# A change to a kernel

A Trainium2 kernel in raw Bass. Each change is traced through the code before it is run; then its result is given, and at the end why.

## The inputs

The reference program's inputs, by name, type and shape:

~~~text
L0_attn_u: float32 [8, 256, 128]
L0_attn_W_in1: float32 [644, 128]
L0_attn_A_log: float32 [4]
L0_attn_conv_w: float32 [384, 384, 4]
L0_attn_conv_b: float32 [384]
L0_attn_prelu_a: float32 []
L0_attn_W_in2: float32 [256, 128]
L0_attn_W_in3: float32 [128, 256]
L0_attn_ln_g: float32 [256]
L0_attn_ln_b: float32 [256]
L0_ffn_wq: float32 [128, 128]
L0_ffn_wk: float32 [128, 128]
L0_ffn_wv: float32 [128, 128]
L0_ffn_wo: float32 [128, 128]
L0_ffn_w_router: float32 [128, 8]
L0_ffn_wg: float32 [8, 128, 384]
L0_ffn_wu: float32 [8, 128, 384]
L0_ffn_wd: float32 [8, 384, 128]
L0_ffn_g1: float32 [128]
L0_ffn_g2: float32 [128]
L0_c: float32 [8, 128]
L0_wmod: float32 [128, 768]
~~~

## The kernel

This version passes the check below. Parts that the changes do not touch are left out, as marked.

~~~python
import concourse.bass as bass
from concourse import mybir
from contextlib import ExitStack
F = mybir.dt.float32
R = mybir.dt.float32r
U32 = mybir.dt.uint32
I32 = mybir.dt.int32
ALU = mybir.AluOpType
ACT = mybir.ActivationFunctionType
B, L, D = 8, 256, 128
T = L // 128
DI = 2 * D
NS = 64
NH = 4
HP = DI // NH
CH = DI + 2 * NS
CB = CH // 128
KS = 4
AH, AD = 16, 8
NG = 4
NJ = AH // NG
MROW = 3 * AD
E, HID = 8, 384
HB = HID // 128
LN_EPS, RMS_EPS = 1e-5, 1e-6
NEG = -1e30
GA, SBM, CBM, GB = range(4)
DMA = 16
RW = D + 2
CAP = B * L
# ... lines 31 to 37 stand in the diff
    def __init__(self, sem, per, back=0):
        self.sem, self.per, self.credit = sem, per, per * back
    def at(self, b, n):
        return b * self.per + (self.credit + n)
def apart(eng, parted):
    eng.sem_inc(parted, 1)
def steps_of(b, n, size=1):
    return slice(b * size, b * size + n) if isinstance(b, int) else bass.ds(b * size, n)
PACKS = (
    (("cT", B), ("wmod", 6 * D)),
    (("const", 640), ("wdtT", NH), ("w2T", DI), ("w1", CB * D), ("alog", NH), ("convb", CB), ("prelu", 1)),
    (("lng", 2), ("lnb", 2), ("g1", 1), ("g2", 1), ("wr", E), ("wqkv", 3 * D), ("wo", D), ("w3T", 2 * D),
     ("rope", 2 * T * AD), ("tables", sum(w for _, w in TABLES))),
)
def adaln_block(nc, x, packs, convw, wg, wu, wd, out, xs, yt):
    top = ExitStack()
    with top:
        def sb(name, shape, dt=F, ctx=top):
            return ctx.enter_context(nc.sbuf_tensor(name, shape, dt))
        X = sb("X", [128, B * T, D])
        MB = sb("MB", [128, B, 4, D])
        def parts(tile, pack):
            part, at = {}, 0
            for name, width in pack:
                part[name] = tile[:, at:at + width]
                at += width
            return part
        PACK = [sb(f"PACK{i}", [128, sum(w for _, w in pack)]) for i, pack in enumerate(PACKS[1:], 1)]
        part = {**parts(PACK[0], PACKS[1]), **parts(PACK[1], PACKS[2])}
        CONST, W1, ALOG = (part[n] for n in ("const", "w1", "alog"))
        WDT2 = PACK[0][:, 640:640 + NH + DI]
        CONVB, PRELU, LNG, LNB, G1, G2 = (part[n] for n in ("convb", "prelu", "lng", "lnb", "g1", "g2"))
        WR, WQKV, WO = (part[n] for n in ("wr", "wqkv", "wo"))
        W3 = part["w3T"].rearrange("p (c d) -> p c d", c=2)
        table = parts(part["tables"], TABLES)
        EIOTA, EOFF, THR, BLK = (table[n] for n in ("eiota", "eoff", "thr", "blk"))
        UPTO = table["upto"].rearrange("p (e f) -> p e f", e=E)
        IDS = table["ids"].rearrange("p (n c) -> p n c", c=2)
        ROPE = part["rope"].rearrange("p (i t d) -> p i t d", i=2, t=T)
        IDENT, UP, TRI = CONST[:, 0:128], CONST[:, 128:256], CONST[:, 256:384]
        MASK = CONST[:, 384:640]
        HALF = sb("HALF", [128, 16])
        H2 = sb("H2", [128, B * T, D])
        with ExitStack() as after:
            RAW = [sb(f"RAW{i}", [128, E, HID], ctx=after) for i in range(2)]
        VH = sb("VH", [128, KS, CH], R)
        VL = sb("VL", [128, KS, CH], R)
        HTH = sb("HTH", [128, B, KS - 1 + L], R)
        HTL = sb("HTL", [128, B, KS - 1 + L], R)
        WD = sb("WD", [128, E, HB, D])
        NQ = 4
        XR = [sb(f"XR{p}", [128, T, 2, RW]) for p in range(2)]
# ... lines 90 to 92 left out
        V8, I8 = sb("V8", [128, T, E]), sb("I8", [128, T, E], U32)
        I8F, POSF = sb("I8F", [128, T, 2]), sb("POSF", [128, T * 2])
        S12, PSEL = sb("S12", [128, T, 2, E]), sb("PSEL", [128, T, 2, E])
        CHOSEN, PRIOR, POSB = (sb(n, [128, T, E]) for n in ("CHOSEN", "PRIOR", "POSB"))
        ONES = sb("ONES", [128, 128])
        EMPTY = sb("EMPTY", [128, FILL, RW])
# ... lines 99 to 116 left out
        emptied = top.enter_context(nc.semaphore("emptied"))
        filled = top.enter_context(nc.semaphore("filled"))
# ... lines 119 to 135 left out
        def d_rows(dve, b, p):
            dve.wait_ge(d_root.sem, d_root.at(b, 1))
            if b >= 2:
                dve.wait_ge(sent[p], 2 * T * DMA * (b // 2))
            for t in range(T):
                nc.vector.tensor_scalar(XR[p][:, t, :, 0:D],
                                        H2[:, steps_of(b * 2 + t, 1), :].to_broadcast([128, 2, D]),
# ... lines 143 to 152 left out
            nc.scalar.activation(XFT[:], P[0][:, 0:T * 128], ACT.Copy, scale=G2).then_inc(d_xt_ev.sem, 1)
        LOGITS = P[0][:, T * 128:T * 128 + T * E].rearrange("p (t e) -> p t e", e=E)
        RANKS = P[0][:, T * 128 + T * E:T * 128 + 2 * T * E]
        def d_logits(pe, b):
            pe.wait_ge(d_xt_ev.sem, d_xt_ev.at(b, 1))
            for t in range(T):
                last = pe.matmul(LOGITS[:, t, :], XFT[:, t * 128:(t + 1) * 128], WR, start=True, stop=True)
            last.then_inc(d_lg_ps.sem, 1)
        def d_choose(dve, b):
            def then(n, ins):
                ins.then_inc(d_route.sem, 1)
                dve.wait_ge(d_route.sem, d_route.at(b, n))
            dve.wait_ge(d_lg_ps.sem, d_lg_ps.at(b, 1))
            apart(dve, parted_d)
            nc.vector.max(V8[:, 0, :], LOGITS[:, 0, :])
            then(1, nc.vector.max(V8[:, 1, :], LOGITS[:, 1, :]))
            nc.vector.tensor_tensor(GAPD[:], V8[:, :, 1], V8[:, :, 0], ALU.subtract).then_inc(d_route.sem, 1)
            nc.vector.max_index(I8[:, 0, :], V8[:, 0, :], LOGITS[:, 0, :])
            then(3, nc.vector.max_index(I8[:, 1, :], V8[:, 1, :], LOGITS[:, 1, :]))
            then(4, nc.vector.tensor_copy(I8F[:], I8[:, :, 0:2]))
            then(5, nc.vector.tensor_tensor(S12[:].rearrange("p t c e -> p (t c) e"),
                                            I8F[:].rearrange("p t c -> p (t c)").unsqueeze(2)
                                            .to_broadcast([128, T * 2, E]),
                                            EIOTA.unsqueeze(1).to_broadcast([128, T * 2, E]), ALU.is_equal))
            then(6, nc.vector.tensor_tensor(CHOSEN[:], S12[:, :, 0, :], S12[:, :, 1, :], ALU.add))
            nc.vector.tensor_tensor(PRIOR[:, 1, :], PRIOR[:, 0, :], CHOSEN[:, 0, :], ALU.add
                                    ).then_inc(d_route.sem, 1)
        def d_exponent(act, b):
            act.wait_ge(d_route.sem, d_route.at(b, 2))
            nc.scalar.activation(EXD[:], GAPD[:], ACT.Exp).then_inc(d_exp.sem, 1)
        def d_rank(pe, b):
            pe.wait_ge(d_route.sem, d_route.at(b, 7))
            pe.matmul(RANKS, TRI, CHOSEN[:].rearrange("p t e -> p (t e)"), start=True, stop=False)
            pe.matmul(RANKS, ONES[:], PRIOR[:].rearrange("p t e -> p (t e)"), start=False, stop=True
                      ).then_inc(d_rank_ps.sem, 1)
        def d_place(dve, b, p):
            dve.wait_ge(d_rank_ps.sem, d_rank_ps.at(b, 1))
            dve.wait_ge(d_exp.sem, d_exp.at(b, 1))
            nc.vector.tensor_scalar(WD1[:], EXD[:], 1.0, None, ALU.add)
            nc.vector.tensor_tensor(PRIOR[:, 0, :], PRIOR[:, 1, :], CHOSEN[:, 1, :], ALU.add)
            nc.vector.tensor_tensor(POSB[:], RANKS.rearrange("p (t e) -> p t e", e=E),
                                    EOFF.unsqueeze(1).to_broadcast([128, T, E]), ALU.add
                                    ).then_inc(d_pos.sem, 1)
            dve.wait_ge(d_pos.sem, d_pos.at(b, 1))
            nc.vector.reciprocal(XR[p][:, :, 0, D + 1], WD1[:])
            nc.vector.tensor_tensor(PSEL[:], S12[:], POSB[:].unsqueeze(2).to_broadcast([128, T, 2, E]),
                                    ALU.mult).then_inc(d_pos.sem, 1)
            dve.wait_ge(d_pos.sem, d_pos.at(b, 2))
            nc.vector.tensor_tensor(XR[p][:, :, 1, D + 1], XR[p][:, :, 0, D + 1], EXD[:], ALU.mult)
            nc.vector.tensor_reduce(POSF[:], PSEL[:].rearrange("p t c e -> p (t c) e"),
                                    axis=mybir.AxisListType.X, op=ALU.add).then_inc(d_pos.sem, 1)
# ... lines 204 to 211 stand in the diff
                for c in range(2):
                    n = 2 * t + c
                    nc.gpsimd.indirect_dma_start(
                        out=xs, out_offset=bass.IndirectOffsetOnAxis(ap=POS[p][:, n:n + 1], axis=0),
                        in_=XR[p][:, t, c, :], in_offset=None).then_inc(sent[p], DMA)
        with ExitStack() as kept:
            def ks(name, shape, dt=F):
                return sb(name, shape, dt, kept)
            U2 = ks("U2", [128, B * T, DI])
            DA = ks("DA", [128, B * T, NH])
            ECS = ks("ECS", [128, B * T, NH])
            EDE = ks("EDE", [128, B * T, NH])
            NT = B * T * NH
            DT = ks("DT", [128, NT])
            with ExitStack() as pre:
                def ps(name, shape, dt=F):
                    return sb(name, shape, dt, pre)
                def sem(name):
                    return pre.enter_context(nc.semaphore(name))
                NGRP = B // 2
                PACK0 = ps("PACK0", [128, sum(w for _, w in PACKS[0])])
                part0 = parts(PACK0, PACKS[0])
                CT, WMOD = part0["cT"], part0["wmod"]
                SIL = ps("SIL", [128, B])
                SA, CA = ps("SA", [128, B]), ps("CA", [128, B])
                CW = ps("CW", [128, KS, CB, CH])
                STAT = ps("STAT", [128, B * T, 6])
                MV = ps("MV", [128, B * T, 2])
                VE, RS = ps("VE", [128, B * T]), ps("RS", [128, B * T])
                XN = ps("XN", [128, 4, D])
                HG = [ps(f"HG{p}", [128, 4, 128]) for p in range(2)]
                in_pack = [sem(f"in_pack{i}") for i in range(len(PACKS))]
                in_x = [sem(f"in_x{i}") for i in range(2)]
                in_conv = [sem(f"in_conv{k}") for k in range(KS)]
                half_set = sem("half_set")
                silu_done = sem("silu_done")
                mod_ps = sem("mod_ps")
                mod_col = sem("mod_col")
                mb_ps = sem("mb_ps")
                mb_ev = sem("mb_ev")
                v_ps = sem("v_ps")
                v_hi = sem("v_hi")
                v_lo = sem("v_lo")
                pads = sem("pads")
                stats = sem("stats")
                root = sem("root")
                xn_done = Signal(sem("xn_done"), 1)
                ht_ps = Signal(sem("ht_ps"), 1)
                ht_ev = Signal(sem("ht_ev"), 2, 2)
                ht_hi = Signal(sem("ht_hi"), 1)
                ht_lo = Signal(sem("ht_lo"), 1, 2)
# ... lines 263 to 266 left out
                def _(sp):
                    def load(i):
                        sp.dma_start([PACK0, *PACK][i][:], packs[i]).then_inc(in_pack[i], DMA)
                    load(0)
                    load(1)
                    for k in range(KS):
                        sp.dma_start(CW[:, k], convw[k]).then_inc(in_conv[k], DMA)
                    load(2)
                    sp.wait_ge(in_pack[2], DMA)
                @block.gpsimd
                def _(pool):
                    nc.gpsimd.memset(HALF[:], -0.5).then_inc(half_set, 1)
                    nc.gpsimd.memset(EMPTY[:, :, 0:D], 0.0)
                    nc.gpsimd.memset(EMPTY[:, :, D + 1:RW], 0.0)
                    nc.gpsimd.memset(EMPTY[:, :, D:D + 1], SPARE).then_inc(emptied, 1)
# ... lines 282 to 286 left out
                                                ).then_inc(root, 1)
                    def group(g, p):
                        pool.wait_ge(ht_hi.sem, ht_hi.at(g, 1))
                        now = steps_of(g * 2, 2)
                        nc.gpsimd.tensor_tensor(HTL[:, now, KS - 1:],
                                                HG[p][:].rearrange("p (b t) d -> p b (t d)", t=T),
                                                HTH[:, now, KS - 1:].bitcast(F), ALU.subtract
                                                ).then_inc(ht_lo.sem, 1)
                    pool.sem_inc(ht_lo.sem, ht_lo.credit)
                    with pool.Fori(0, NGRP // 2) as i:
                        group(i * 2, 0)
                        group(i * 2 + 1, 1)
                @block.scalar
                def _(act):
                    for i in range(2):
                        act.dma_start(X[:, 8 * i:8 * i + 8, :], x[:, 8 * i:8 * i + 8, :]
                                      ).then_inc(in_x[i], DMA)
                    act.sem_inc(u2_ev.sem, u2_ev.credit)
                    act.wait_ge(in_pack[0], DMA)
                    nc.scalar.activation(SIL[:], CT, ACT.Silu).then_inc(silu_done, 1)
                    def modulate(b):
                        act.wait_ge(mb_ps, b + 1)
                        nc.scalar.activation(MB[:, b].rearrange("p m d -> p (m d)"), P[5 + b % 2][:], ACT.Copy
                                             ).then_inc(mb_ev, 1)
                    def fold(k):
                        act.wait_ge(v_ps, k + 1)
                        nc.scalar.activation(VH[:, k], P[5 + k % 2][:, 0:CH], ACT.Copy).then_inc(v_hi, 1)
                    fold(0)
                    fold(1)
                    def group(g, p):
                        act.wait_ge(ht_ev.sem, ht_ev.at(g, 2))
                        nc.scalar.activation(HTH[:, steps_of(g * 2, 2), KS - 1:],
                                             HG[p][:].rearrange("p (b t) d -> p b (t d)", t=T), ACT.Copy
                                             ).then_inc(ht_hi.sem, 1)
                        for n in range(4):
                            act.wait_ge(u2_ps.sem, u2_ps.at(g, n + 1))
                            nc.scalar.activation(DT[:, steps_of(g * 4 + n, NH, NH)], P[1 + n][:, 0:NH],
                                                 ACT.Copy)
                            nc.scalar.activation(U2[:, steps_of(g * 4 + n, 1), :]
                                                 .rearrange("p t d -> p (t d)"),
                                                 P[1 + n][:, NH:NH + DI], ACT.Gelu).then_inc(u2_ev.sem, 1)
                    modulate(0)
                    modulate(1)
                    group(0, 0)
                    modulate(2)
                    modulate(3)
                    group(1, 1)
                    for b in range(4, B):
                        modulate(b)
                    fold(2)
# ... lines 337 to 347 stand in the diff
                        for n in range(4):
                            at = steps_of(g * 4 + n, 1)
                            last = nc.vector.tensor_scalar(XN[:, n, :], X[:, at, :], MV[:, at, 0],
                                                           RS[:, at], ALU.subtract, ALU.mult)
                        last.then_inc(xn_done.sem, 1)
                    def fold(k):
                        dve.wait_ge(v_hi, k + 1)
                        nc.vector.tensor_tensor(VL[:, k], P[5 + k % 2][:, 0:CH], VH[:, k].bitcast(F),
                                                ALU.subtract).then_inc(v_lo, 1)
                    def turned(g, p):
                        dve.wait_ge(ht_ps.sem, ht_ps.at(g, 1))
                        dve.wait_ge(u2_ps.sem, u2_ps.at(g - 2, 4))
                        dve.wait_ge(ht_lo.sem, ht_lo.at(g - 2, 1))
                        for n in range(2):
                            nc.vector.tensor_scalar(
                                HG[p][:, 2 * n:2 * n + 2, :].rearrange("p t d -> p (t d)"),
                                P[7 * p][:, n * 256:(n + 1) * 256], CA[:, steps_of(g * 2 + n, 1)],
                                SA[:, steps_of(g * 2 + n, 1)], ALU.mult, ALU.add).then_inc(ht_ev.sem, 1)
                    dve.sem_inc(ht_ev.sem, ht_ev.credit)
                    dve.wait_ge(silu_done, 1)
                    dve.wait_ge(mod_ps, 1)
                    nc.vector.tensor_copy(SA[:], P[3][:, 0:B]).then_inc(mod_col, 1)
                    nc.vector.tensor_scalar(CA[:], P[3][:, B:2 * B], 1.0, None, ALU.add).then_inc(mod_col, 1)
                    for half in range(2):
                        mine = range(half * 8, half * 8 + 8)
                        dve.wait_ge(in_x[half], DMA)
                        for n in mine:
                            last = nc.vector.bn_stats(STAT[:, n, :], X[:, n, :])
                        last.then_inc(stats, 1)
                        dve.wait_ge(stats, 3 * half + 1)
                        for n in mine:
                            last = nc.vector.bn_aggr(MV[:, n, :], STAT[:, n, :])
                        last.then_inc(stats, 1)
                        dve.wait_ge(stats, 3 * half + 2)
                        mine = slice(half * 8, half * 8 + 8)
                        nc.vector.tensor_scalar(VE[:, mine], MV[:, mine, 1], LN_EPS, None, ALU.add
                                                ).then_inc(stats, 1)
                    for t in (HTH, HTL):
                        last = nc.vector.memset(t[:, :, 0:KS - 1].bitcast(F), 0.0)
                    last.then_inc(pads, 1)
                    dve.wait_ge(root, 1)
                    normed(0)
                    fold(0)
                    fold(1)
                    with dve.Fori(0, (NGRP - 2) // 2) as i:
                        turned(i * 2, 0)
                        normed(i * 2 + 1)
                        turned(i * 2 + 1, 1)
                        dve.wait_ge(root, 2)
                        normed(i * 2 + 2)
# ... lines 398 to 403 left out
                def _(pe):
# ... lines 405 to 411 left out
                    pe.wait_ge(in_pack[1], DMA)
# ... lines 413 to 424 left out
                    def modulate(b):
# ... lines 426 to 429 left out
                        pe.matmul(P[5 + b % 2][:], SIL[:, b:b + 1].to_broadcast([128, 128]),
                                  WMOD[:, 2 * D:6 * D], start=True, stop=True).then_inc(mb_ps, 1)
                    def fold(k):
                        pe.wait_ge(in_conv[k], DMA)
# ... lines 434 to 455 left out
            with ExitStack() as main:
# ... lines 457 to 521 left out
                QT = ms("QT", [128, NG, L], R)
                KT = ms("KT", [128, NG, L], R)
                MX = ms("MX", [128, T, NJ, NG])
                MN = ms("MN", [128, T, 2, NJ, NG], R)
                MT = ms("MT", [NJ * 2 * NG, L], R)
                PT = ms("PT", [128, NJ, NG, 3 * 128])
                OV = ms("OV", [128, NJ, L])
                REC = ms("REC", [128, T, AH])
                O = ms("O", [128, T, AH, AD])
                OT = ms("OT", [128, T, D])
                rope_s = signal("rope_s", 2, 1)
                qk_hi = signal("qk_hi", 2)
                qk_lo = signal("qk_lo", 2, 1)
                qkt_ps = signal("qkt_ps", 4, 1)
                qkt_a = signal("qkt_a", 2, 1)
                qkt_d = signal("qkt_d", 2, 1)
                s_ps = signal("s_ps", 12)
                s_max = signal("s_max", 12, 1)
                mn = signal("mn", 2)
                mt_ps = signal("mt_ps", 1, 1)
                mt_ev = signal("mt_ev", 1, 1)
                m_dma = signal("m_dma", 2 * DMA, 1)
                p_ps = signal("p_ps", 12)
                p_ev = signal("p_ev", 12, 1)
                p_sel = signal("p_sel", 8)
                pv_ps = signal("pv_ps", 4, 1)
                ov_ev = signal("ov_ev", 3)
                ov_ps = signal("ov_ps", 2, 1)
                pv_r = signal("pv_r", 2)
                pv_ev = signal("pv_ev", 2, 1)
                ot_ps = signal("ot_ps", 1, 1)
                ot_ev = signal("ot_ev", 1, 1)
                wo_ps = signal("wo_ps", 1, 1)
                SIGN, MAG = ms("SIGN", [128, B, D]), ms("MAG", [128, B, D])
                scratch = PT[:].rearrange("p j g l -> p (j g l)")
                U1, EX, LG, GAP, EQ = (scratch[:, i * NT:(i + 1) * NT] for i in range(5))
                dt_fix = main.enter_context(nc.semaphore("dt_fix"))
                dt_act = main.enter_context(nc.semaphore("dt_act"))
                sums_ps = main.enter_context(nc.semaphore("sums_ps"))
                sums_ev = main.enter_context(nc.semaphore("sums_ev"))
                mod_fix = main.enter_context(nc.semaphore("mod_fix"))
                parted = main.enter_context(nc.semaphore("parted_m"))
                zeroed = main.enter_context(nc.semaphore("zeroed"))
                block = main.enter_context(nc.Block())
                ORDER = {
                    "pe": "Bxt Cqk0 Cqk1 Bseg0 Bcb Cs0 Cs1 Aconv0 Dxt Bseg1 Cs2 Cs3 By0 Bst Cs4 Cs5 Dlg By1 "
                          "Cs6 Cs7 Cs8 Cs9 Drk Cs10 Cs11 Bhn Cm Bw3 Afix Aconv1 Cp0 Cp1 Cpv0 Bhxt Cp2 Cpv1 "
                          "Bqkv0 Bqkv1 Cp3 Cpv2 Cov0 Cov1 Asums Aconv2 Cot Cwo",
                    "act": "Bxt Cqk0 Cqk1 Dsq Bct Adt Bseg0 Dxt Bseg1 Bst Aconv0 Dex Bhn Cm Cp0 Aconv1 Cp1 "
                           "Cpv0 Bsq Bhxt Cp2 Cpv1 Asums Bqkv0 Bqkv1 Cp3 Cpv2 Bv Bsplit Cot Aconv2",
                    "dve": "Afix Cqk0 Cqk1 Bcb Bmod Dve Cs0 Cs1 Dxr Adt Cs2 Cs3 By0 Cs4 Cs5 By1 Drt Cs6 Cs7 "
# ... lines 573 to 579 stand in the diff
                    return lambda b, p: step() if isinstance(b, int) and b == 0 else None
                def rounds(name, eng, steps):
                    for r in range(-1, B + 1):
                        for step in ORDER[name].split():
                            b = r + SHIFT[step[0]]
                            if 0 <= b < B and step in steps and (step[0] != "D" or b < B - 1):
                                steps[step](b, b % 2)
                QKT, SC, MAXT, PR, PV, OVT, OTT, PROJ = 0, 4, 16, (17, 20, 24, 28), (23, 27, 31), 32, 34, 35
                USES = 36
                def c_bank(n):
                    return P[5 + n % 3]
                def freed(b, n):
                    n -= 3
                    if n < 0:
                        b, n = b - 1, n + USES
                    if n >= PROJ:
                        return h2_done.sem, h2_done.at(b, 1)
                    if n >= OTT:
                        return ot_ev.sem, ot_ev.at(b, 1)
                    if n >= OVT:
                        return pv_ev.sem, pv_ev.at(b, n - OVT + 1)
                    if n in PV:
                        return ov_ev.sem, ov_ev.at(b, PV.index(n) + 1)
                    if n >= PR[0]:
                        return p_ev.sem, p_ev.at(b, [at + i for at in PR for i in range(3)].index(n) + 1)
                    if n == MAXT:
                        return mt_ev.sem, mt_ev.at(b, 1)
                    if n >= SC:
                        return s_max.sem, s_max.at(b, n - SC + 1)
                    read = (qkt_a, qkt_d)[n % 2]
                    return read.sem, read.at(b, n // 2 + 1)
                def score_block(n):
                    if n < 4:
                        return n, 0, range(NG)
                    return (n - 4) // 2, 1, range((n % 2) * 2, (n % 2) * 2 + 2)
                @block.tensor
                def _(pe):
                    start(pe, conv_ps, seg_ps, st_ps, y_ps, hnt_ps, w3_ps, qkv_ps, qkt_ps, mt_ps, pv_ps,
                          ov_ps, ot_ps, wo_ps)
                    def conv(c):
                        def step(b, p):
                            pe.wait_ge(conv_ev.sem, conv_ev.at(*((b - 1, 3), (b - 1, 2), (b, 1))[c]))
                            if c == 1:
                                pe.wait_ge(d_pos.sem, d_pos.at(b - 3, 1))
                            for k in range(KS):
                                hi, lo = (w[:, k, c * 128:(c + 1) * 128] for w in (VH, VL))
                                for m, (w, ht) in enumerate(((hi, HTH), (hi, HTL), (lo, HTH))):
                                    last = pe.matmul(
                                        P[(c + 1) % 2][:, 0:L], w,
                                        ht[:, steps_of(b, 1), k:k + L].rearrange("p b l -> p (b l)"),
                                        start=(k + m == 0), stop=(k == KS - 1 and m == 2))
# ... lines 631 to 692 left out
                    def b_w3(b, p):
# ... lines 694 to 738 left out
                    def c_m(b, p):
# ... lines 740 to 746 left out
                    def c_p(j):
                        def step(b, p):
                            if j == 0:
                                pe.wait_ge(m_dma.sem, m_dma.at(b, 2 * DMA))
# ... lines 751 to 812 left out
                    rounds("pe", pe, {"Dxt": d_turn_free, "Dlg": lambda b, p: d_logits(pe, b),
# ... lines 814 to 817 left out
                                "Bst": b_st, "By0": b_y(0), "By1": b_y(1), "Bhn": b_hn, "Bw3": b_w3,
                                "Bhxt": b_hxt, "Bqkv0": b_qkv(0), "Bqkv1": b_qkv(1),
                                "Cqk0": c_qkt(0), "Cqk1": c_qkt(1),
                                **{f"Cs{n}": c_s(n) for n in range(12)}, "Cm": c_m,
# ... lines 822 to 825 left out
                def _(act):
# ... lines 827 to 905 left out
                    def c_m(b, p):
                        act.wait_ge(mt_ps.sem, mt_ps.at(b, 1))
                        act.wait_ge(m_dma.sem, m_dma.at(b - 1, 2 * DMA))
# ... lines 909 to 948 left out
                    rounds("act", act, {"Dsq": lambda b, p: d_square(act, b),
# ... lines 950 to 955 left out
                                 "Bqkv0": b_qkv(0), "Bqkv1": b_qkv(1), "Bv": b_v, "Bsplit": b_split, "Cqk0": c_qkt(0), "Cqk1": c_qkt(1), "Cm": c_m,
# ... lines 957 to 959 left out
                def _(dve):
# ... lines 961 to 972 left out
                    def b_cb(b, p):
# ... lines 974 to 976 left out
                        nc.vector.tensor_tensor(CBS[:], P[3][:, 128:384].rearrange("p (t l) -> p t l", t=T),
                                                TRI.unsqueeze(1).to_broadcast([128, T, 128]), ALU.mult
# ... lines 979 to 984 left out
                    def b_y1(b, p):
                        dve.wait_ge(y_ps.sem, y_ps.at(b, 2))
                        nc.vector.tensor_tensor(
                            OFF[:].rearrange("p (h d) -> p h d", h=NH),
                            P[2][:, DI:2 * DI].rearrange("p (h d) -> p h d", h=NH),
                            ECS[:, steps_of(b * 2 + 1, 1), :].rearrange("p t h -> p (t h)").unsqueeze(2)
                            .to_broadcast([128, NH, HP]), ALU.mult).then_inc(hv.sem, 1)
# ... lines 992 to 1018 left out
                    def b_w3(b, p):
                        now = steps_of(b * 2, 2)
                        gate = MB[:, steps_of(b, 1), GA, :].to_broadcast([128, T, D])
# ... lines 1022 to 1048 left out
                    def b_x2(b, p):
                        scale, shift = (MB[:, steps_of(b, 1), m, :].to_broadcast([128, T, D])
# ... lines 1051 to 1059 left out
                    def b_rope(b, p):
                        dve.wait_ge(qkv_ev.sem, qkv_ev.at(b, 2))
                        dve.wait_ge(qk_lo.sem, qk_lo.at(b - 1, 2))
                        cos, sin = (ROPE[:, i].unsqueeze(2).to_broadcast([128, T, 2 * AH, AD])
# ... lines 1064 to 1096 left out
                    def c_m(b, p):
# ... lines 1098 to 1106 left out
                    def c_ov(t):
                        def step(b, p):
# ... lines 1109 to 1115 left out
                            nc.vector.tensor_tensor(O[:, t].rearrange("p (g j) d -> p g j d", j=NJ),
                                                    o[:, :, :, 0:AD],
                                                    rec.unsqueeze(3).to_broadcast([128, NG, NJ, AD]),
# ... lines 1119 to 1125 left out
                    def a_dt():
# ... lines 1127 to 1147 left out
                        nc.vector.scalar_tensor_tensor(
                            out=DA[:], in0=LG.rearrange("p (t h) -> p t h", h=NH), scalar=-1.0,
                            in1=ALOG.unsqueeze(1).to_broadcast([128, B * T, NH]), op0=ALU.mult,
# ... lines 1151 to 1184 left out
                    rounds("dve", dve, {"Dve": lambda b, p: d_variance(dve, b),
# ... lines 1186 to 1192 left out
                                 "Bw3": b_w3, "Bstat": b_stat, "Bx1": b_x1, "Bx2": b_x2, "Bsq": b_sq, "Brope": b_rope, "Cqk0": c_qkt(0), "Cqk1": c_qkt(1),
                                 **{f"Cs{n}": c_s(n) for n in range(12)}, "Cm": c_m, "Cov0": c_ov(0),
                                 "Cov1": c_ov(1), "Cwo": c_o})
                @block.gpsimd
                def _(pool):
                    def a_g(b, p):
                        if isinstance(b, int) and b == 0:
                            pool.wait_ge(dt_fix, 10)
                        for t in range(T):
                            pool.wait_ge(seg_ps.sem, seg_ps.at(b - 1, t + 1))
                            nc.gpsimd.tensor_tensor(
                                G[t][:], TRI.unsqueeze(1).to_broadcast([128, NH, 128]),
                                DA[:, steps_of(b * 2 + t, 1), :].rearrange("p t h -> p (t h)").unsqueeze(2)
                                .to_broadcast([128, NH, 128]), ALU.mult).then_inc(g_done.sem, 1)
                    def b_seg(t):
                        def step(b, p):
                            if t == 0:
                                pool.wait_ge(cb_ev.sem, cb_ev.at(b, 1))
                            pool.wait_ge(seg_ev.sem, seg_ev.at(b, t + 1))
                            nc.gpsimd.tensor_tensor(EL[t][:], EL[t][:],
                                                    CBS[:, t, :].unsqueeze(1).to_broadcast([128, NH, 128]),
                                                    ALU.mult).then_inc(m_done.sem, 1)
                        return step
                    def b_st(b, p):
                        pool.wait_ge(xt_ev.sem, xt_ev.at(b, 1))
                        pool.wait_ge(st_ps.sem, st_ps.at(b - 1, 1))
                        nc.gpsimd.tensor_tensor(
                            XD[:], XT[:, 0, :].rearrange("p (h d) -> p h d", h=NH),
                            EDE[:, steps_of(b * 2, 1), :].rearrange("p t h -> p (t h)").unsqueeze(2)
                            .to_broadcast([128, NH, HP]), ALU.mult).then_inc(xd_done.sem, 1)
                    def power(done, ready, n):
                        def step(b, p):
                            pool.wait_ge(ready.sem, ready.at(b, n))
                            nc.gpsimd.tensor_tensor(RSB[:], VEB[:], HALF[:, 0:T], ALU.pow
                                                    ).then_inc(done.sem, 1)
                        return step
                    def b_split(b, p):
                        pool.wait_ge(qk_hi.sem, qk_hi.at(b, 2))
                        for s in range(2):
                            at = AD * (2 - s)
                            nc.gpsimd.tensor_tensor(
                                QS[:, :, s, :, at:at + AD], TA[:, :, s * AH:(s + 1) * AH, :],
                                QS[:, :, s, :, 0:AD].bitcast(F), ALU.subtract).then_inc(qk_lo.sem, 1)
                    def c_p(j):
                        def step(b, p):
                            for at, n in ((0, 2), (L, 3)):
                                pool.wait_ge(p_ev.sem, p_ev.at(b, 3 * j + n))
                                apart(pool, parted)
                                block = PT[:, j, :, at:at + 128]
                                nc.gpsimd.affine_select(out=block, in_=block, compare_op=ALU.is_ge, fill=0.0,
                                                        base=0, pattern=[[0, NG], [1, 128]],
                                                        channel_multiplier=-1).then_inc(p_sel.sem, 1)
                        return step
                    start(pool, qk_lo, m_done)
                    start(pool, d_root)
                    rounds("pool", pool, {"Dpw": lambda b, p: d_power(pool, b),
                                          "Dsc": lambda b, p: d_send(pool, b, p),
                                          "Ag": a_g, "Bseg0": b_seg(0), "Bseg1": b_seg(1), "Bst": b_st, "Bhv": power(root_b, hv, 7),
                                  "Bw3": power(root_x, x1, 5), "Bsq": power(root_r, rms, 1),
                                  "Bsplit": b_split, **{f"Cp{j}": c_p(j) for j in range(NJ)}})
                @block.sync
                def _(sp):
                    def c_m(b, p):
                        sp.wait_ge(mt_ev.sem, mt_ev.at(b, 1))
# ... lines 1257 to 1262 stand in the diff
                        sp.wait_ge(conv_ps.sem, conv_ps.at(b, 3))
                        for raw, w in zip(RAW, (wg, wu)):
# ... lines 1265 to 1271 stand in the diff
            def signal(name, per, back=0):
                return Signal(moe.enter_context(nc.semaphore(name)), per, back)
            def start(eng, *signals):
                for s in signals:
                    eng.sem_inc(s.sem, s.credit)
            WH = [es(f"WH{i}", [128, E, HID], R) for i in range(2)]
            WL = [es(f"WL{i}", [128, E, HID], R) for i in range(2)]
            NX, NYB = 3, 4
            XB = [es(f"XB{i}", [128, CHK, RW]) for i in range(NX)]
            XH = [es(f"XH{i}", [128, CHK * 128], R) for i in range(2)]
            XL = [es(f"XL{i}", [128, CHK * 128], R) for i in range(2)]
            SG = [es(f"SG{i}", [128, HID]) for i in range(2)]
            GU = [es(f"GU{i}", [128, HID]) for i in range(2)]
            GUT = [es(f"GUT{i}", [128, HID]) for i in range(2)]
            YB = [es(f"YB{i}", [128, D]) for i in range(NYB)]
            GT = es("GT", [128, E, CAP // 128])
            BEFORE, NB, END = es("BEFORE", [128, E, E]), es("NB", [128, E]), es("END", [128, E])
            PAST, PICK = es("PAST", [128, NBLK, E]), es("PICK", [128, NBLK, E])
            EXP_OF, START_OF, ROW_OF = (es(n, [128, NBLK]) for n in ("EXP_OF", "START_OF", "ROW_OF"))
            TBL = es("TBL", [128, 2, NBLK], I32)
            IDX = [es(f"IDX{i}", [128, CHK], U32) for i in range(NX)]
            YL = [es(f"YL{g}", [128, 4, 2, D]) for g in range(B // 2)]
            RES = [es(f"RES{g}", [128, 4, D]) for g in range(B // 2)]
            def mark(name):
                return moe.enter_context(nc.semaphore(name))
            w_hi, w_lo_gate, w_lo_up = mark("w_hi"), mark("w_lo_gate"), mark("w_lo_up")
            PARTS = [slice(0, 2), slice(2, 5), slice(5, E)]
            cnt_ps = mark("cnt_ps")
            tables = mark("tables")
            tbl_row, tbl_exp = mark("tbl_row"), mark("tbl_exp")
            xb_in = [mark(f"xb_in{i}") for i in range(NX)]
            xt_ps, x_hi, x_lo, idx_ready = (mark(n) for n in ("xt_ps", "x_hi", "x_lo", "idx_ready"))
            gate_ps, up_ps, silu, gu_done = (mark(n) for n in ("gate_ps", "up_ps", "silu", "gu_done"))
            gut_ps, gut_ev, dn_ps, y_ev = (mark(n) for n in ("gut_ps", "gut_ev", "dn_ps", "y_ev"))
            y_out = [mark(f"y_out{i}") for i in range(NYB)]
            base = mark("base")
            yl_in = [mark(f"yl_in{g}") for g in range(B // 2)]
            fin = [mark(f"fin{g}") for g in range(B // 2)]
            stored = mark("stored")
            def blocks_of(c):
                return range(c * CHK, min((c + 1) * CHK, NBLK))
            block = moe.enter_context(nc.Block())
            @block.sync
            def _(sp):
                for p in range(2):
                    sp.wait_ge(sent[p], 2 * T * DMA * (B // 2))
                sp.wait_ge(tbl_row, 1)
                for c in range(NCHK):
                    k = c % NX
                    if c >= NX:
                        sp.wait_ge(xt_ps, c - NX + 1)
                        sp.wait_ge(y_ev, blocks_of(c - NX)[-1] + 1)
                        sp.wait_ge(idx_ready, c - NX + 1)
                    for j, i in enumerate(blocks_of(c)):
                        row = sp.value_load(TBL[0:1, 0, i:i + 1], min_val=0, max_val=E * CAP - 128)
                        sp.dma_start(XB[k][:, j, :], xs[bass.ds(row, 128), :]).then_inc(xb_in[k], DMA)
                for k in range(NYB):
                    sp.wait_ge(y_out[k], DMA * len(range(k, NBLK, NYB)))
                by_token = yt.rearrange("(n p c) d -> p n c d", p=128, c=2)
                for g in range(B // 2):
                    sp.dma_start(YL[g][:], by_token[:, 4 * g:4 * g + 4]).then_inc(yl_in[g], DMA)
                for g in range(B // 2):
                    sp.wait_ge(fin[g], 3)
                    sp.dma_start(out[:, 4 * g:4 * g + 4, :], RES[g][:]).then_inc(stored, DMA)
                sp.wait_ge(stored, B // 2 * DMA)
            @block.gpsimd
            def _(pool):
# ... lines 1339 to 1344 left out
                for i in range(NBLK):
# ... lines 1346 to 1349 left out
                    nc.gpsimd.indirect_dma_start(
                        out=yt, out_offset=bass.IndirectOffsetOnAxis(ap=IDX[c % NX][:, j:j + 1], axis=0),
                        in_=YB[i % NYB][:], in_offset=None, bounds_check=B * L * 2 - 1, oob_is_err=False
                        ).then_inc(y_out[i % NYB], DMA)
                    g, half = divmod(i - 4, 2)
                    if 0 <= g < B // 2:
                        now = steps_of(g * 4, 4)
                        if half == 0:
                            by_batch = H2[:, now, :].rearrange("p (b t) d -> p b t d", t=T)
                            nc.gpsimd.tensor_tensor(by_batch, by_batch,
                                                    MB[:, steps_of(g * 2, 2), GB, :].unsqueeze(2)
                                                    .to_broadcast([128, 2, T, D]), ALU.mult).then_inc(base, 1)
# ... lines 1362 to 1366 left out
            def _(act):
# ... lines 1368 to 1372 left out
                act.wait_ge(in_w, 2 * DMA)
# ... lines 1374 to 1402 left out
            def _(dve):
# ... lines 1404 to 1417 left out
                COUNT = P[1][:, 0:E]
                then(1, nc.vector.tensor_tensor(GT[:], COUNT.unsqueeze(2).to_broadcast([128, E, CAP // 128]),
                                                THR.unsqueeze(1).to_broadcast([128, E, CAP // 128]), ALU.is_gt))
                then(2, nc.vector.tensor_reduce(NB[:], GT[:], **ADD))
                then(3, nc.vector.tensor_tensor(BEFORE[:], NB[:].unsqueeze(1).to_broadcast([128, E, E]), UPTO,
                                                ALU.mult))
                then(4, nc.vector.tensor_reduce(END[:], BEFORE[:], **ADD))
                then(5, nc.vector.tensor_tensor(PAST[:], BLK.unsqueeze(2).to_broadcast([128, NBLK, E]),
                                                END[:].unsqueeze(1).to_broadcast([128, NBLK, E]), ALU.is_ge))
                nc.vector.tensor_reduce(EXP_OF[:], PAST[:], **ADD)
                then(6, nc.vector.tensor_tensor(PICK[:], PAST[:], NB[:].unsqueeze(1).to_broadcast([128, NBLK, E]),
                                                ALU.mult))
                nc.vector.tensor_scalar(EXP_OF[:], EXP_OF[:], float(E - 1), None, ALU.min)
# ... lines 1431 to 1433 left out
                nc.vector.tensor_scalar(ROW_OF[:], EXP_OF[:], float(CAP), None, ALU.mult)
                then(9, nc.vector.tensor_scalar(START_OF[:], START_OF[:], 128.0, None, ALU.mult))
                then(10, nc.vector.tensor_tensor(ROW_OF[:], ROW_OF[:], START_OF[:], ALU.add))
                then(11, nc.vector.tensor_scalar(ROW_OF[:], ROW_OF[:], float(E * CAP - 128), None, ALU.min))
# ... lines 1438 to 1449 left out
                def addresses(c):
                    n = len(blocks_of(c))
                    dve.wait_ge(xb_in[c % NX], DMA * CHK * (c // NX) + DMA * n)
                    if c >= NX:
                        for k in range(NYB):
                            dve.wait_ge(y_out[k], DMA * len(range(k, blocks_of(c - NX)[-1] + 1, NYB)))
                    nc.vector.tensor_copy(IDX[c % NX][:, 0:n], XB[c % NX][:, 0:n, D]).then_inc(idx_ready, 1)
                def result(i):
                    c, j = i // CHK, i % CHK
                    dve.wait_ge(dn_ps, i + 1)
                    if i >= NYB:
                        dve.wait_ge(y_out[i % NYB], DMA * (i // NYB))
# ... lines 1462 to 1482 left out
                for g in range(B // 2):
                    by_batch = RES[g][:].rearrange("p (b t) d -> p b t d", t=T)
                    dve.wait_ge(yl_in[g], DMA)
# ... lines 1486 to 1488 left out
                    nc.vector.tensor_tensor(by_batch, by_batch, MB[:, steps_of(g * 2, 2), GB, :].unsqueeze(2)
                                            .to_broadcast([128, 2, T, D]), ALU.mult).then_inc(fin[g], 1)
# ... lines 1491 to 1494 left out
            def _(pe):
# ... lines 1496 to 1499 left out
                pe.matmul(P[1][:, 0:E], ONES[:], PRIOR[:, 0, :], start=True, stop=True).then_inc(cnt_ps, 1)
                def turn(c):
                    k = c % NX
                    pe.wait_ge(xb_in[k], DMA * CHK * (c // NX) + DMA * len(blocks_of(c)))
# ... lines 1504 to 1510 left out
                def gate_up(i):
# ... lines 1512 to 1515 left out
                    e = pe.value_load(TBL[0:1, 1, i:i + 1], min_val=0, max_val=E - 1)
# ... lines 1517 to 1543 left out
                pe.wait_ge(in_wd, DMA)
# ... lines 1545 to 1561 left out
def kernel(**inputs):
# ... lines 1563 to 1580 left out
    e8, blk, tok = np.arange(E), np.arange(NBLK), np.arange(B * T)[None, :, None]
    tables = np.concatenate([
        rows(e8), rows(e8 * CAP - 1), rows(np.arange(CAP // 128) * 128), rows(e8[None, :] <= e8[:, None]),
# ... lines 1584 to 1606 left out
    data = {
# ... lines 1608 to 1611 left out
        "wd": a["L0_ffn_wd"].reshape(E, HB, 128, D).transpose(2, 0, 1, 3),
# ... lines 1613 to 1620 left out
    xs = nc.dram_tensor("rows_by_expert", (E * CAP, RW), mybir.dt.float32, kind="Internal").ap()
    yt = nc.dram_tensor("rows_by_token", (B * L * 2, D), mybir.dt.float32, kind="Internal").ap()
    adaln_block(nc, args["x"], [args[f"pack{i}"] for i in range(len(PACKS))], args["convw"], args["wg"],
                args["wu"], args["wd"], out, xs, yt)
# ... lines 1625 to 1627 left out
~~~

## The check

Each version is built for the chip and then run in the instruction-level simulator with its race detector on. The run must end, and the outputs must be finite and agree with the reference within bounds. A version can fail by a data race, a semaphore race, a deadlock, NaN or inf, wrong values, a read of memory that it has not written, or a refusal by the build. The simulator fills memory that was never written with NaN and refuses most reads of bytes that still belong to an earlier tile.

## Change 1, to the kernel above

~~~diff
--- before.py
+++ after.py
@@ -31,7 +31,7 @@
 NBLK = (2 * B * L + E * 127) // 128
 CHK = 4
 NCHK = -(-NBLK // CHK)
-FILL, REPEAT = 4, 4
+FILL = 2
 SPARE = 1e6
 TABLES = (("eiota", E), ("eoff", E), ("thr", CAP // 128), ("upto", E * E), ("blk", NBLK), ("ids", B * T * 2))
 class Signal:
@@ -204,8 +204,7 @@
             dve.wait_ge(d_pos.sem, d_pos.at(b, 3))
             nc.vector.tensor_copy(POS[p][:], POSF[:]).then_inc(d_pos.sem, 1)
         def d_send(pool, b, p):
-            if b == 0:
-                pool.wait_ge(filled, E * CAP // (128 * FILL * REPEAT) * DMA)
+            pool.wait_ge(filled, (b + 1) * DMA)
             pool.wait_ge(d_pos.sem, d_pos.at(b, 4))
             apart(pool, parted_d)
             for t in range(T):
@@ -337,11 +336,6 @@
                     group(2, 0)
                     group(3, 1)
                     fold(3)
-                    act.wait_ge(emptied, 1)
-                    regions = xs.rearrange("(p m r n) w -> m p r (n w)", p=128, r=REPEAT, n=FILL)
-                    for m in range(E * CAP // (128 * FILL * REPEAT)):
-                        act.dma_start(regions[m], EMPTY[:].rearrange("p n w -> p (n w)").unsqueeze(1)
-                                      .to_broadcast([128, REPEAT, FILL * RW])).then_inc(filled, DMA)
                 @block.vector
                 def _(dve):
                     def normed(g):
@@ -573,7 +567,7 @@
                            "Bhv Cs8 Cs9 Dps Bhn Cs10 Cs11 Cm Aout0 Cmod Bw3 Bstat Bx1 Bx2 Bsq Aout1 Brope Cov0 "
                            "Cov1 Aout2 Cwo",
                     "pool": "Dpw Bst Bseg0 Bseg1 Bhv Dsc Bw3 Cp0 Cp1 Bsq Cp2 Cp3 Bsplit Ag",
-                    "sp": "Cm Bw3",
+                    "sp": "Cm Bfill Bw3",
                 }
                 SHIFT = {"A": 1, "B": 0, "C": -1, "D": -2}
                 def only_first(step):
@@ -1257,6 +1251,13 @@
                         for c in range(2):
                             sp.dma_start(QT[MROW + c::32, :, :].bitcast(F),
                                          MT[c * AH:(c + 1) * AH, :].bitcast(F)).then_inc(m_dma.sem, DMA)
+                    regions = xs.rearrange("(e b p n) w -> b p e (n w)", e=E, b=B, n=FILL)
+                    def b_fill(b, p):
+                        sp.wait_ge(emptied, 1)
+                        if b:
+                            sp.wait_ge(filled, b * DMA)
+                        sp.dma_start(regions[b], EMPTY[:].rearrange("p n w -> p (n w)").unsqueeze(1)
+                                     .to_broadcast([128, E, FILL * RW])).then_inc(filled, DMA)
                     def b_w3(b, p):
                         if not isinstance(b, int) or b < B - 1:
                             return
@@ -1265,7 +1266,7 @@
                             sp.dma_start(raw[:], w).then_inc(in_w, DMA)
                     start(sp, m_dma)
                     sp.dma_start(WD[:], wd).then_inc(in_wd, DMA)
-                    rounds("sp", sp, {"Cm": c_m, "Bw3": b_w3})
+                    rounds("sp", sp, {"Cm": c_m, "Bfill": b_fill, "Bw3": b_w3})
         with ExitStack() as moe:
             def es(name, shape, dt=F):
                 return sb(name, shape, dt, moe)
~~~

### Trace

1. The hunks, in order.
 - Constants: `FILL, REPEAT = 4, 4` becomes `FILL = 2`, so `EMPTY` shrinks to [128, 2, 130].
 - `d_send`: the one wait at b == 0 becomes `pool.wait_ge(filled, (b + 1) * DMA)` on every call.
 - Scalar engine, first block: the wait on `emptied` and all the fill DMAs into `xs` go.
 - `ORDER["sp"]` gains `Bfill` between `Cm` and `Bw3`.
 - Sync engine, main block: `b_fill` is added, touching `xs`, `EMPTY`, `emptied` and `filled`.
 - `rounds("sp", ...)` registers `"Bfill": b_fill`.

2. Names and space. `REPEAT` appears in the printed code only in the two removed places. `EMPTY` falls from 4*130*4 = 2080 to 2*130*4 = 1040 bytes per partition, so space is freed. `RAW`, whose bytes are reused by `VH`, `VL`, `HTH` and `HTL`, is allocated before `EMPTY`; that overlap does not move. Later buffers shift together. Uses in left-out lines cannot be judged.

3. Shape of the fill. `xs` has E*CAP = 8*2048 = 16384 rows of RW = 130. In `"(e b p n) w -> b p e (n w)"` with e=8, b=8, n=2, p comes out as 16384/128 = 128. Steps in rows are e: 2048, b: 256, p: 2, n: 1. Since n steps 130 elements and w has 130, `(n w)` merges into one run of 260. `regions[b]` is therefore [128, 8, 260]. The source, `EMPTY` flattened to [128, 260], unsqueezed and broadcast to [128, 8, 260], has the same shape. Its zero step is on a source, which the Trainium skill allows (repeats are a fault only in a destination), and its partition is dim 0. There are 128*8 = 1024 runs of 1040 bytes; over 16 engines that is about 64 each, far from 65,535. The destination names each element once.

4. Coverage. Fill b writes, for every expert e, rows e*2048 + 256b to e*2048 + 256b + 255. Fill 0 takes local rows 0..255, fill 3 takes 768..1023, fill 7 takes 1792..2047. Together they cover all 2048 rows of each expert. The widths cover columns 0..D-1, D and D+1, which the three memsets of `EMPTY` write. The last memset carries `.then_inc(emptied, 1)`. Each Q7 core works through Pool instructions in order on its own partitions, and an instruction's completion needs every core, so the third completion follows the first two.

5. Trips of sp. `SHIFT` gives B 0 and C -1. Round -1: nothing. Round 0: Cm would have b=-1, skipped; fill 0 waits `emptied` >= 1 only. Round 1: Cm(0), then fill 1 after `filled` >= 16. Round 4: Cm(3), fill 4 after 64. Round 7: Cm(6), fill 7 after 112, then Bw3(7). Round 8: Cm(7). Eight fills are issued, total 128. `step[0] != "D"` does not cut `Bfill`, so b=7 is included.

6. Can a wait on `filled` be met by the wrong increments? The skill's DMA page warns that two DMAs in flight on one semaphore can fill each other's count. Here fill b is issued only after `filled` >= 16b, so only one is in flight. At Pool's wait for 16(b+1), no increment of fill b+1 can exist before that value is reached. The count therefore certifies fills 0..b.

7. Does each scatter land on rows already filled, and could a later fill erase one? `d_choose` sets `CHOSEN` from the two one-hot rows, so a token adds at most one to an expert: `nc.vector.max` and `max_index` give separate places for the two. A batch has 256 tokens. `RANKS` is `TRI` on `CHOSEN` plus `ONES` on `PRIOR`, and `PRIOR[:, 0, :]` carries earlier batches. With `eoff` = e*CAP - 1, the row is e*2048 + rank - 1, rank at most 256(b+1). Scatter 0 stays in local rows 0..255, scatter 3 in 0..1023, scatter 7 in 0..2047. Those rows belong to fills 0..b, which the Pool wait proves landed.

8. The reverse overlap. Scatter b-1 can be in flight beside fill b, since Pool waits only for 16b. Its highest local row is 256b - 1, and fill b begins at 256b. Bytes are disjoint for any data, with equality at the edge only when every token so far chose one expert. Would a detector that charges the indirect write with all of `xs` object? The passing kernel leaves the four scatters of one batch unordered among themselves, all with `out=xs`. They share the Pool queue, but one queue does not order their writes, so this suggests that a scatter is checked by its real rows; it shows no scatter beside a fill in flight on another queue, though. By real addresses nothing overlaps; some risk remains here.

9. Deadlock. Pool's `Dsc` for b runs in round b+2 and needs fill b, issued by sp in round b after Cm(b-1). Cm(b-1) depends on round-b work (`mt_ev`), none of which needs scatter b, two rounds later. XR reuse through `sent[p]` in `d_rows` asks for scatter b-2, and scatter b-2 needs fill b-2, older still. Fill b's own waits are on `emptied` and, for b > 0, on the previous fill. For b=7, `rounds` excludes D, so its call must come in the left-out lines 1339 to 1344 of the last block; fill 7 is issued by sp in round 7, so a wait for 128 there is met.

10. Removed waits. Scalar's wait on `emptied` guarded only its fills in the printed lines; `HALF` has its own `half_set`. Sp now waits `emptied` itself. `emptied` and `filled` are both entered in `top`, so they survive the change of block. `EMPTY` is also in `top`, and no printed line rewrites it.

11. Final reads. Sp waits `sent[p]` at 2*2*16*4 = 256 for both p before loading rows. Batch 7's scatters set off only after `filled` >= 128, so all eight fills precede every read of `xs`, including rows no token took, which hold zeros and `SPARE`. The row that `sp.value_load` reads comes from `ROW_OF`, which `ALU.min` clamps to E*CAP - 128, inside the filled area.

12. Forecast. No certain fault appears. The riskiest new access is fill b beside scatter b-1; the bound rank <= 256b against `regions[b]` starting at 256b keeps them apart, and `pool.wait_ge(filled, (b + 1) * DMA)` orders each scatter after its own fill. If it fails, a reported race on `xs` is the likeliest form. The version is expected to pass.

Verdict before the run: it passes the check (chance of passing: 83 in 100).

### Result

The version passed the check. It also gave the right result on a Trainium2 chip.

## Why change 1 passed

A near version failed with a semaphore race:

~~~text
SemaphoreRace: Pool (I-5166) waits for semaphore $117 filled >= 16, which can be met by SP (I-5572) (incremented it to 16) and also by SP (I-5577) (incremented it to 32): on hardware the wait may pass after either.
~~~

From that version to this one:

~~~diff
--- before.py
+++ after.py
@@ -1255,4 +1255,6 @@
                     def b_fill(b, p):
                         sp.wait_ge(emptied, 1)
+                        if b:
+                            sp.wait_ge(filled, b * DMA)
                         sp.dma_start(regions[b], EMPTY[:].rearrange("p n w -> p (n w)").unsqueeze(1)
                                      .to_broadcast([128, E, FILL * RW])).then_inc(filled, DMA)
~~~

The weak place is one semaphore, `filled`, counted by eight DMAs while `d_send` now waits for intermediate values: `pool.wait_ge(filled, (b + 1) * DMA)`. The rule is on a skill page: with two DMAs in flight on one semaphore, early engine completions of the later one can fill the count of the earlier one.

In `b_fill`, `sp.wait_ge(filled, b * DMA)` keeps it right. Fill b is issued only after `filled` reaches 16b, so one fill is in flight at a time, and `filled >= 16(b+1)` proves fills 0 to b landed.

The near version lacks only that wait. Its message has Pool (I-5166) waiting for `filled >= 16`, which SP (I-5572), to 16, or SP (I-5577), to 32, could meet. These are likely fills 0 and 1: nothing printed between them makes SP wait for fill 0. Message and page agree.

The kernel before the change had several fills on the one semaphore too, but Pool waited once, for `E * CAP // (128 * FILL * REPEAT) * DMA` = 128, the full sum of its 8 DMAs, which no part can meet early.

Fill b may still run beside scatter b-1. That scatter ends by local row 256b - 1 of an expert and `regions[b]` begins at 256b, so the bytes differ.

The trace in hindsight. The forecast was right. Step 6 decided it: it named the shared-semaphore hazard and closed it with the wait that the near version lacks. Recounted: 1024 runs, 64 per engine, 8 fills to 128, fill b at local rows 256b to 256b + 255, 256 on each `sent[p]`.

Step 9's place for the `d_send` call of batch 7 is inferred, since lines 1339 to 1344 are left out, and step 7's rank bound needs the values of `TRI`, `ONES` and the first `PRIOR`, also not printed. The doubt left in step 8, whether the detector would object to a scatter beside a fill of `xs`, is settled for the simulator run: it did not. The chip run gave the right result as well.

To carry over. When one wait for the total of several DMAs on a semaphore is split into waits for intermediate counts, check that each DMA on that semaphore which a wait does not count is ordered after that wait or after the increments it counts, as the issuing engine's own wait does here.
